# A change to a kernel

A Trainium2 kernel in raw Bass. Each change is traced through the code before it is run; then its result is given, and at the end why.

## The inputs

From the reference program:

~~~python
kernel_name = 'mk_gnn_resnorm_d2_gnn_r8_237d4e'
~~~

The reference program's inputs, by name, type and shape:

~~~text
x: float32 [6250, 128]
src: int32 [100000]
dst: int32 [100000]
edge_attr_3: float32 [100000, 3]
edge_weight: float32 [100000]
L0_gnn_W_lin: float32 [128, 128]
L0_gnn_Wf1: float32 [50, 128]
L0_gnn_bf1: float32 [128]
L0_gnn_Wf2: float32 [128, 128]
L0_gnn_bf2: float32 [128]
L0_gnn_Wm1: float32 [128, 128]
L0_gnn_bm1: float32 [128]
L0_gnn_Wm2: float32 [128, 128]
L0_gnn_bm2: float32 [128]
L1_gnn_W_up0: float32 [32, 32]
L1_gnn_W_up1: float32 [32, 32]
L1_gnn_mlp_w0: float32 [8, 64]
L1_gnn_mlp_b0: float32 [64]
L1_gnn_mlp_w1: float32 [64, 64]
L1_gnn_mlp_b1: float32 [64]
L1_gnn_mlp_w2: float32 [64, 128]
L1_gnn_mlp_b2: float32 [128]
L1_gnn_W_out0: float32 [64, 32]
L1_gnn_W_out1: float32 [64, 32]
~~~

## The kernel

This version passes the check below. Parts that the changes do not touch are left out, as marked.

~~~python
from contextlib import ExitStack
import math
import numpy as np
import concourse.bass as bass
from concourse import mybir
F32 = mybir.dt.float32
BF16 = mybir.dt.bfloat16
I32 = mybir.dt.int32
I16 = mybir.dt.int16
ALU = mybir.AluOpType
ACT = mybir.ActivationFunctionType
AXES = mybir.AxisListType
P = 128
HALF_CHUNKS = 4
HALF = HALF_CHUNKS * P
SLOTS = 4
# ... lines 17 to 22 stand in the diff
BESSEL = 8
MUL = 32
HIDDEN = 64
AVG_DEGREE = 16.0
SPREAD = 64
ROWS = RADIAL + BESSEL
FAR = 64.0
def padded_edges(edges):
    return -(-edges // (SLOTS * HALF)) * SLOTS * HALF
def pad_receiver(nodes):
    return -(-nodes // P) * P
class Counter:
    def __init__(self, eng=None, it=0):
        self.eng, self.it, self.known = eng, it, {}
    def value(self, scale, offset):
        if self.eng is None:
            return offset
        if (scale, offset) not in self.known:
            self.known[scale, offset] = self.eng.snap(self.it * scale + offset)
        return self.known[scale, offset]
class Half:
    def __init__(self, rel, count, counter=None):
        self.rel, self.count, self.counter = rel, count, counter or Counter()
        self.slot, self.pair_slot, self.parity = rel % SLOTS, rel // 2 % 2, rel % 2
    def real(self):
        return self.counter.eng is not None or 0 <= self.rel < self.count
    def before(self, k):
        return Half(self.rel - k, self.count, self.counter)
    def number(self, scale=1, plus=0):
        return self.counter.value(SLOTS * scale, self.rel * scale + plus)
    def upto(self, back=0):
        return self.counter.value(SLOTS, self.rel + 1 - back)
    def pair_upto(self, back=0):
        return self.counter.value(SLOTS // 2, self.rel // 2 + 1 - back)
    def pair(self):
        return self.counter.value(SLOTS // 2, self.rel // 2)
    def uses(self, scale, back=0):
        return self.counter.value(scale, (self.rel // SLOTS + 1 - back) * scale)
def wait(eng, sem, value):
    if not isinstance(value, int) or value > 0:
        eng.wait_ge(sem, value)
def for_halves(eng, iterations, step, behind):
    count = iterations * SLOTS
    peeled = min(2, iterations)
    for n in range(peeled * SLOTS):
        step(Half(n, count))
    if iterations > peeled:
        with eng.Fori(peeled, iterations) as it:
            counter = Counter(eng, it)
            for s in range(SLOTS):
                step(Half(s, count, counter))
# ... lines 74 to 109 stand in the diff
            step(back(0))
    for_units(eng, nodes, own, 0)
def build(nc, x, src, dst, edge_attr, edge_weight, W_lin, Wf1, bf1, Wf2, bf2, Wm1, bm1, Wm2, bm2,
          W_up0, W_up1, mlp_w0, mlp_b0, mlp_w1, mlp_b1, mlp_w2, mlp_b2, W_out0, W_out1, out, ctx):
    nodes, chans = x.shape
    edges = src.shape[0]
    iterations = edges // (SLOTS * HALF)
# ... lines 117 to 120 left out
    tiles = -(-nodes // P)
    last_unit = -(-nodes // (UNIT_TILES * P)) - 1
    width = tiles * P + P
    all_windows = width // WINDOW
    assert chans == P and pairs <= P and all_windows % 2 == 0
    def sb(name, shape, dt=F32):
        return ctx.enter_context(nc.sbuf_tensor(name, shape, dt))
    def sem(name):
        return ctx.enter_context(nc.semaphore(name))
    def sems(name, n):
        return [sem(f"{name}{i}") for i in range(n)]
    h_dram = nc.dram_tensor("h_table", (nodes, P), F32).ap()
    v_dram = nc.dram_tensor("up_table", (nodes, P), F32).ap()
    near_dram = nc.dram_tensor("near_lengths", (halves, HALF), F32).ap()
    emb_dram = nc.dram_tensor("radial_embedding", (pairs, 2 * BESSEL, HALF), F32).ap()
    x_sb = sb("x_sb", [P, tiles, P])
    sums = sb("sums", [P, 2, width])
    scratch = sums[:, 1, :]
    windows_iota = sb("windows_iota", [P, all_windows * WINDOW], I16)
    iota = sb("iota", [P, WINDOW])
    ident = sb("ident", [P, P])
    ones = sb("ones", [P, 1])
    ones_bf = sb("ones_bf", [3, P], BF16)
    eps = sb("eps", [P, 1])
# ... lines 145 to 156 left out
    cols = sb("cols", [P, 6])
    bf1_c, bf1_s, bm1_c, bm1_s, b0_c, b1_c = (cols[:, i:i + 1] for i in range(6))
# ... lines 159 to 189 left out
    h1 = sb("h1", [P, 2, HALF])
    h2 = sb("h2", [P, 2, HALF])
    msg_flat = msg[:, :, :, :].rearrange("p a b c -> p (a b c)")
    src_f, rel2 = msg_flat[0:pairs, 0:PAIR], msg_flat[0:pairs, PAIR:2 * PAIR]
    rel_f = rel2.rearrange("g (a b) -> g a b", b=HALF)
    def rows_of(like):
        return like[0:pairs, :, :].rearrange("p a b -> p (a b)")
    fits, beyond = rows_of(h1), rows_of(h2)
    unit_in = sb("unit_in", [P, 2, UNIT_TILES, P])
# ... lines 199 to 213 stand in the diff
    s_gathering = sem("s_gathering")
    s_pool = sem("s_pool")
    d_rows = sems("d_rows", 4)
    s_near, d_near = sem("s_near"), sem("d_near")
    d_wlin, d_weights, d_bias = sem("d_wlin"), sem("d_weights"), sem("d_bias")
    d_x, d_bases, d_up = sem("d_x"), sem("d_bases"), sem("d_up")
    d_bparts = sem("d_bparts")
    s_blocks = sem("s_blocks")
    s_dve = sem("s_dve")
    s_own = sem("s_own")
    s_wT, s_wTc = sem("s_wT"), sem("s_wTc")
    s_turn, s_turned = sem("s_turn"), sem("s_turned")
    s_act = sem("s_act")
    s_weights = sem("s_weights")
    s_flag, s_fits = sem("s_flag"), sem("s_fits")
    d_emb = sems("d_emb", 2)
    s_norm = sem("s_norm")
    def unit_sems(phase):
        by_dma = {k: sems(f"{phase}_{k}", 2) for k in ("loaded", "stored")}
        return by_dma | {k: sem(f"{phase}_{k}") for k in
                         ("normed", "turned", "copied", "product", "ready")}
    def dense_sems(phase):
        return {k: sem(f"{phase}_{k}") for k in
# ... lines 237 to 245 stand in the diff
        own = (("squared", "basis", "capped", "exped", "logged", "soft"),
               ("act1", "filt2", "act2", "dots", "scaled", "dot"))[layer]
        return by_dma | {k: sem(f"L{layer}_{k}") for k in
# ... lines 249 to 254 stand in the diff
    def by_chunk(tile_T, h):
        return tile_T[:, :, :].rearrange("p a b -> p (a b)")[:, at(h.number(HALF_CHUNKS), HALF_CHUNKS)]
    @block.gpsimd
    def _(pool):
        g = nc.gpsimd
        g.memset(ident[:], 0.0).then_inc(s_pool, 1)
        pool.wait_ge(s_pool, 1)
        g.affine_select(out=ident[:], in_=ident[:], compare_op=ALU.not_equal, fill=1.0, base=0,
# ... lines 263 to 271 left out
        constant(g.memset(eps[:], LN_EPS))
# ... lines 273 to 296 left out
        def table_stored(sm):
            for s in range(2):
                pool.wait_ge(sm["stored"][s], 16 * (last_unit // 2 + (s <= last_unit % 2)))
        def gather(sm, table):
            def step(h):
                if h.parity == 0:
                    wait(pool, sm["picked"], h.pair_upto())
                wait(pool, sm["msg"], h.upto(SLOTS))
                pool.sem_inc(s_gathering, 1)
                for j in range(HALF_CHUNKS):
                    pick = picks[:, h.pair_slot, (h.parity) * HALF_CHUNKS + j:
                                 (h.parity) * HALF_CHUNKS + j + 1]
                    pool.indirect_dma_start(sent[:, h.slot, j, :], None, table,
                                            bass.IndirectOffsetOnAxis(pick, 0))\
                        .then_inc(sm["landed"][h.slot], 16)
            for_halves(pool, iterations, step, 0)
        table_stored(table0)
        gather(L0, h_dram)
        pool.wait_ge(dense0["first"], last_unit + 1)
        pool.wait_ge(s_norm, 3)
        g.memset(sums[:, :, :], 0.0).then_inc(s_zeroed, 1)
# ... lines 318 to 320 left out
    def _(sp):
        sp.dma_start(src_i[:], src.rearrange("(g e) -> g e", e=PAIR)).then_inc(d_rows[0], 16)
        sp.dma_start(W_lin_sb[:], W_lin).then_inc(d_wlin, 16)
        def load_x(u):
            wait(sp, table0["turned"], u.upto(2))
            rows = x[at(u.tile(P), u.cols), :]
            sp.dma_start(unit_in[0:u.rows, u.slot, 0:u.tiles, :],
                         rows.rearrange("(t p) c -> p t c", p=u.rows))\
                .then_inc(table0["loaded"][u.slot], 16)
        each_unit(sp, nodes, load_x)
        sp.wait_ge(s_near, 1)
        sp.dma_start(near_dram.rearrange("(g a) e -> g (a e)", a=2), wt_rows[:]).then_inc(d_near, 16)
        sp.wait_ge(s_weights, 1)
        for part in range(3):
            sp.dma_start(bias3[part:part + 1, :, :], bparts[:, part, :])\
                .then_inc(d_bparts, 16)
        wt_halves = edge_weight.rearrange("(n e) -> n e", e=HALF)
        whole = nodes // P
        pieces = 4
        assert whole % pieces == 0
        def load_features(piece):
            n = whole // pieces
            some = slice(piece * n, (piece + 1) * n)
            rows = x[some.start * P:some.stop * P, :].rearrange("(t p) c -> p t c", p=P)
            sp.dma_start(x_sb[:, some, :], rows).then_inc(d_x, 16)
            if piece == 0 and nodes % P:
                sp.dma_start(x_sb[0:nodes % P, whole, :], x[whole * P:nodes, :]).then_inc(d_x, 16)
        def load_layer1_weights():
            sp.wait_ge(s_blocks, 1)
            for s in range(2):
                sp.dma_start(w0_sb[s * BESSEL:(s + 1) * BESSEL, s * HIDDEN:(s + 1) * HIDDEN], mlp_w0)\
                    .then_inc(d_up, 16)
                sp.dma_start(w1_sb[s * HIDDEN:(s + 1) * HIDDEN, s * HIDDEN:(s + 1) * HIDDEN], mlp_w1)\
                    .then_inc(d_up, 16)
                sp.dma_start(w2_sb[s * HIDDEN:(s + 1) * HIDDEN, :], mlp_w2).then_inc(d_up, 16)
            sp.dma_start(W_up_sb[0:MUL, 0:MUL], W_up0).then_inc(d_up, 16)
            for c in range(3):
                cs = slice(MUL * (c + 1), MUL * (c + 2))
                sp.dma_start(W_up_sb[MUL + c:P:3, cs], W_up1).then_inc(d_up, 16)
                sp.dma_start(W_out_in[cs, 0, :], W_out1[MUL:2 * MUL, :]).then_inc(d_up, 16)
                sp.dma_start(W_out_in[cs, 1, :], W_out1[0:MUL, :]).then_inc(d_up, 16)
            sp.dma_start(W_out_in[0:MUL, 0, :], W_out0[0:MUL, :]).then_inc(d_up, 16)
            sp.dma_start(W_out_in[0:MUL, 1, :], W_out0[MUL:2 * MUL, :]).then_inc(d_up, 16)
        def move_basis(h):
# ... lines 365 to 369 left out
            read, stored = h.upto(3), h.uses(32, 1)
            if h.real():
                wait(sp, d_emb[g], stored)
                wait(sp, L0["filt1"], read)
                for s in range(2):
                    first = s * SPREAD
                    sp.dma_start(basis[first:first + RADIAL, g, :],
                                 wt_halves[at(h.number(1, s), 1), :].broadcast_to([RADIAL, HALF]))\
                        .then_inc(L0["r_in"][g], 16)
                    sp.dma_start(basis[first + RADIAL:first + ROWS, g, :],
                                 near_dram[at(h.number(1, s), 1), :].broadcast_to([BESSEL, HALF]))\
                        .then_inc(L0["r_in"][g], 16)
            if b.real():
                g = b.pair_slot
                wait(sp, L0["basis"], b.pair_upto())
                for s in range(2):
                    sp.dma_start(emb_dram[at(pair_b, 1), s * BESSEL:(s + 1) * BESSEL, :]
# ... lines 387 to 389 left out
            if h.counter.eng is None and h.pair() < pieces:
# ... lines 391 to 393 left out
        sp.wait_ge(s_const, 9)
        sp.wait_ge(d_near, 16)
        for_halves(sp, iterations, move_basis, 2)
        def load_embedding(h):
            if h.parity:
                return
            g = h.pair_slot
            wait(sp, L1["filt1"], h.pair_upto(2))
            sp.dma_start(emb_in[:, g, :], emb_dram[at(h.pair(), 1), :, :].rearrange("a k e -> (a k) e"))\
                .then_inc(L1["r_in"][g], 16)
# ... lines 404 to 417 stand in the diff
        act.dma_start(dst_i[:], dst.rearrange("(g e) -> g e", e=PAIR)).then_inc(d_rows[1], 16)
        act.dma_start(attr, edge_attr.rearrange("(g e) c -> g (e c)", e=PAIR)).then_inc(d_rows[3], 16)
        act.dma_start(wt_rows[:], edge_weight.rearrange("(g e) -> g e", e=PAIR))\
            .then_inc(d_rows[2], 16)
        act.wait_ge(s_wT, 1)
        a.activation(W_linT[:], bank[6][:, 0:P], ACT.Copy).then_inc(s_wTc, 1)
        def copy_tables(sm, table, scale):
            def step(back):
                u, b = back(0), back(2)
                if u is not None:
                    wait(act, sm["turned"], u.upto())
                    wait(act, sm["product"], u.upto(2))
                    a.activation(unit_T[:, u.slot, 0:u.cols], bank[u.slot][:, 0:u.cols], ACT.Copy)\
                        .then_inc(sm["copied"], 1)
                if b is not None:
                    wait(act, sm["product"], b.upto())
                    wait(act, sm["stored"][b.slot], b.uses(16, 1))
                    rows_b = unit_out[0:b.rows, b.slot, 0:b.tiles, :]
                    a.activation(rows_b, quads[2 + b.slot][0:b.rows, 0:b.tiles, :], ACT.Copy,
                                 scale=scale).then_inc(sm["ready"], 1)
                    wait(act, sm["ready"], b.upto())
                    rows = table[at(b.tile(P), b.cols), :].rearrange("(t p) c -> p t c", p=b.rows)
                    act.dma_start(rows, rows_b).then_inc(sm["stored"][b.slot], 16)
            for_units(act, nodes, step, 2)
        copy_tables(table0, h_dram, 1.0)
        act.wait_ge(s_norm, 1)
        a.activation(norm, norm, ACT.Sqrt).then_inc(s_norm, 1)
        a.preload_act_table_set("natural_log_exp_and_others")
        def pick(sm, h):
            for s in range(2):
                wait(act, sm["landed"][h.slot + s], h.uses(64, 1))
            cols2 = srcT[:, :, :].rearrange("p a b -> p (a b)")[:, at(h.number(HALF_CHUNKS), 2 * HALF_CHUNKS)]
            a.activation(picks[:, h.pair_slot, :], cols2, ACT.Copy)\
                .then_inc(sm["picked"], 1)
        def make_basis(h):
            g = h.pair_slot
            used = slice(0, SPREAD + ROWS)
            rows = basis[used, g, :]
            wait(act, L0["r_in"][g], h.uses(64))
            a.activation(rows, rows, ACT.Square, bias=neg_centers[used, :])\
                .then_inc(L0["squared"], 1)
            wait(act, L0["squared"], h.pair_upto())
            a.activation(rows, rows, ACT.Exp, scale=exp_scale[used, :], bias=exp_bias[used, :])\
                .then_inc(L0["basis"], 1)
        def soft_log(sm, parity, n, cols_n, use):
            wait(act, sm["capped"], use)
            tile_ = soft[:, parity, 0:cols_n]
            a.activation(tile_, tile_, ACT.Exp).then_inc(sm[n[0]], 1)
            wait(act, sm[n[0]], use)
            a.activation(tile_, tile_, ACT.Ln, scale=0.5, bias=half_const[:, :])\
# ... lines 468 to 472 left out
            b = h.before(2)
            if b.real():
                soft_log(L0, b.parity, ("exped", "logged"), HALF, b.upto())
        act.wait_ge(s_turned, 2)
        act.wait_ge(s_weights, 1)
        for_halves(act, iterations, layer0, 2)
# ... lines 479 to 488 stand in the diff
                pick(L1, h)
                g = h.pair_slot
                wait(act, L1["filt1"], h.pair_upto())
                wait(act, L1["filt2"], h.pair_upto(2))
                a.activation(h1[:, g, :], bank[0][:], ACT.Silu, bias=b0_c).then_inc(L1["act1"], 1)
            if h.parity == 1:
                b = h.before(1)
                if b.real():
                    g = b.pair_slot
                    wait(act, L1["filt2"], b.pair_upto())
                    wait(act, L1["filt"], b.upto(3))
# ... lines 500 to 513 stand in the diff
        pe.wait_ge(s_ident, 1)
        pe.wait_ge(d_wlin, 16)
        t_.transpose(bank[6][:, 0:P], W_lin_sb[:], ident[:]).then_inc(s_wT, 1)
        turns = [0]
        def turn_rows(rows):
            if turns[0] >= 2:
                pe.wait_ge(s_turned, turns[0] - 1)
            for j, r in enumerate(rows):
                last = t_.transpose(quads[6 + turns[0] % 2][:, j, 0:pairs], r,
                                    ident[0:pairs, 0:pairs])
            last.then_inc(s_turn, 1)
# ... lines 525 to 539 left out
        def turn_unit(sm, u):
            if sm is table0:
                wait(pe, sm["loaded"][u.slot], u.uses(16))
# ... lines 543 to 545 left out
            for t in range(u.tiles):
                last = t_.transpose(bank[u.slot][:, t * P:t * P + u.rows],
                                    unit_in[0:u.rows, u.slot, t, :], ident[0:u.rows, 0:u.rows])
            last.then_inc(sm["turned"], 1)
        def product_unit(sm, u, weight):
            wait(pe, sm["copied"], u.upto())
            wait(pe, sm["ready"], u.upto(2))
            for t in range(u.tiles):
                last = t_.matmul(quads[2 + u.slot][0:u.rows, t, :],
                                 unit_T[:, u.slot, t * P:t * P + u.rows], weight[:],
                                 start=True, stop=True)
            last.then_inc(sm["product"], 1)
        def tables(sm, weight):
            def step(back):
                if back(0) is not None:
                    turn_unit(sm, back(0))
                if back(1) is not None:
                    product_unit(sm, back(1), weight)
            for_units(pe, nodes, step, 1)
# ... lines 565 to 568 left out
        t_.matmul(bank[6][0:1, 0:1], fits_row[:], ones[0:pairs, :], start=True, stop=True)\
            .then_inc(s_flag, 1)
        def products(out_bank, n_tiles, rows, lhs, weight, which):
            for j in range(n_tiles):
                t_.matmul(out_bank[0:rows, j, :], lhs(j), weight, start=(j == 0), stop=False,
                          skip_group_check=True)
            return t_.matmul(out_bank[0:rows, 0:n_tiles, :], ones_bf[:, 0:rows],
                             bias3[:, which:which + 1, :].broadcast_to([3, n_tiles, P]),
                             start=False, stop=True, skip_group_check=True)
        def window_sums(sm, h, outputs):
# ... lines 579 to 581 left out
            wait(pe, sm["added"], b.upto())
            ps = winps[p][:, :].rearrange("p (k n) -> p k n", n=WINDOW)
            for k in range(outputs):
                for j in range(HALF_CHUNKS):
                    last = t_.matmul(ps[:, k, :], msg[:, p, j, k * P:(k + 1) * P],
                                     onehot[:, p, j, :], start=(j == 0),
                                     stop=(j == HALF_CHUNKS - 1))
            last.then_inc(sm["window"], 1)
        def every_window(sm, ev, h, outputs):
            p = h.parity
            first = h.number(all_windows // 2)
            with pe.Fori(1, all_windows // 2 + 1) as i:
                use = pe.snap(i + first)
                wait(pe, sm["msg"], h.upto())
                for q in range(2):
                    ps = winps[q][:, :].rearrange("p (k n) -> p k n", n=WINDOW)
                    pe.wait_ge(ev["onehot"][q], use)
                    pe.wait_ge(ev["added"][q], use)
                    for k in range(outputs):
                        for j in range(HALF_CHUNKS):
                            last = t_.matmul(ps[:, k, :], msg[:, p, j, k * P:(k + 1) * P],
                                             onehot[:, q, j, :], start=(j == 0),
                                             stop=(j == HALF_CHUNKS - 1))
                    last.then_inc(ev["window"][q], 1)
        def hidden0(h):
# ... lines 607 to 610 left out
            rows = slice(p * SPREAD, p * SPREAD + RADIAL)
            t_.matmul(filtA[h.slot][:, :], Wf1_sb[rows, :], basis[rows, g, :], start=True, stop=True)\
                .then_inc(L0["filt1"], 1)
        def filter0(h):
# ... lines 615 to 618 left out
            products(filtB[p], HALF_CHUNKS, P, lambda j: hid[:, p, j * P:(j + 1) * P], Wf2_sb[:], 0)\
                .then_inc(L0["filt"], 1)
        def hidden1(h):
            g = h.pair_slot
            wait(pe, L1["r_in"][g], h.uses(16))
            b = h.before(2)
            wait(pe, L1["act1"], b.pair_upto())
            t_.matmul(bank[0][:, :], w0_sb[:], emb_in[:, g, :], start=True, stop=True)\
                .then_inc(L1["filt1"], 1)
        def second1(h):
# ... lines 629 to 632 left out
            t_.matmul(bank[1][:, :], w1_sb[:], h1[:, g, :], start=True, stop=True)\
                .then_inc(L1["filt2"], 1)
        def filter1(h):
# ... lines 636 to 639 left out
            rows = slice(p * HIDDEN, (p + 1) * HIDDEN)
            products(filtB[p], HALF_CHUNKS, P, lambda j: h2[rows, g, j * P:(j + 1) * P],
# ... lines 642 to 673 left out
        def tables_read(sm):
            pe.wait_ge(sm["ready"], last_unit + 1)
# ... lines 676 to 684 left out
        def dense_first(u):
            n = u.cols
            wait(pe, dense0["hidden"], u.upto(2))
            t_.matmul(filtA[u.slot][:, 0:n], Wm1_sb[:], sums[:, 0, at(u.tile(P), n)],
                      start=True, stop=True).then_inc(dense0["first"], 1)
        def dense_second(u):
            wait(pe, dense0["added"], u.upto(2))
            wait(pe, dense0["hidden"], u.upto())
            products(filtB[u.slot], u.tiles, u.rows,
                     lambda t: hid[:, u.slot, t * P:t * P + u.rows], Wm2_sb[:], 1)\
                .then_inc(dense0["second"], 1)
        def dense(back):
            if back(0) is not None:
                dense_first(back(0))
            if back(2) is not None:
                dense_second(back(2))
        pe.wait_ge(L0["added"], halves)
        for_units(pe, nodes, dense, 2)
        pe.wait_ge(d_up, 16 * 18)
        tables(table1, W_up_sb)
        tables_read(table1)
        flag = pe.value_load(sorted_flag[0:1, 0:1], min_val=0, max_val=1)
        with pe.If(flag):
# ... lines 708 to 724 stand in the diff
        steps = [0]
        def then(ins):
            steps[0] += 1
            ins.then_inc(s_own, 1)
            dve.wait_ge(s_own, steps[0])
        turned = [0]
        def copy_turn(tile_T):
            for j in (0, 4):
                turned[0] += 1
                dve.wait_ge(s_turn, turned[0])
                v.tensor_copy(tile_T[:, :, j:j + 4].rearrange("p g j -> p j g"),
                              quads[6 + (turned[0] - 1) % 2][:, :, 0:pairs]).then_inc(s_turned, 1)
        for w_sb in (w0_sb, w1_sb, W_up_sb, W_outA, W_outB):
            last = v.memset(w_sb[:], 0.0)
        last.then_inc(s_blocks, 1)
# ... lines 740 to 746 left out
        v.tensor_tensor(rel_f, d3, d3[:, :, 0:1].broadcast_to([pairs, 2, HALF]),
                        ALU.subtract).then_inc(s_dve, 1)
# ... lines 749 to 753 left out
        then(v.tensor_scalar(beyond, wt_rows[:], 1.0, FAR, ALU.is_gt, ALU.mult))
        v.scalar_tensor_tensor(out=wt_rows[:], in0=wt_rows[:], scalar=0.0, in1=beyond, op0=ALU.max,
                               op1=ALU.add).then_inc(s_near, 1)
        dve.wait_ge(s_turned, 12)
        raw = dirT[:, :, :, :].rearrange("p g j c -> p (g j c)")
        then(v.tensor_tensor(squares, raw, raw, ALU.mult))
        v.tensor_reduce(norm, squares.rearrange("p (e c) -> p e c", c=3), AXES.X, ALU.add)\
            .then_inc(s_norm, 1)
        then(v.tensor_scalar(fits, rel2, 0.0, None, ALU.is_ge))
        then(v.scalar_tensor_tensor(out=fits, in0=rel2, scalar=float(WINDOW), in1=fits,
                                    op0=ALU.is_lt, op1=ALU.mult))
        then(v.scalar_tensor_tensor(out=fits, in0=dst_f[:], scalar=float(nodes), in1=fits,
                                    op0=ALU.is_ge, op1=ALU.max))
        v.tensor_reduce(fits_row[:], fits, AXES.X, ALU.min).then_inc(s_fits, 1)
        then(v.memset(sums[:, 0, :], 0.0))
        dve.wait_ge(s_const, 9)
        delta = np.float32(CUTOFF) / np.float32(RADIAL - 1)
        number = neg_centers
        then(v.tensor_scalar(is_radial[:], number[:], float(RADIAL), None, ALU.is_lt))
        then(v.tensor_scalar(is_bessel[:], number[:], float(RADIAL), None, ALU.is_ge))
        then(v.tensor_scalar(exp_bias[:], number[:], -float(RADIAL), -1.0 / (BESSEL - 1), ALU.add,
                             ALU.mult))
        then(v.tensor_tensor(exp_bias[:], exp_bias[:], is_bessel[:], ALU.mult))
        then(v.scalar_tensor_tensor(out=number[:], in0=number[:], scalar=-float(delta),
                                    in1=is_radial[:], op0=ALU.mult, op1=ALU.mult))
        then(v.tensor_tensor(neg_centers[:], number[:], exp_bias[:], ALU.add))
        then(v.tensor_scalar(exp_bias[:], is_bessel[:], 0.5 * math.log(BESSEL), None, ALU.mult))
        then(v.tensor_scalar(exp_scale[:], is_radial[:], -float(1.0 / (2.0 * delta * delta)), None,
                             ALU.mult))
        then(v.scalar_tensor_tensor(out=exp_scale[:], in0=is_bessel[:],
                                    scalar=-0.5 * (BESSEL - 1) ** 2, in1=exp_scale[:],
                                    op0=ALU.mult, op1=ALU.add))
        dve.wait_ge(d_bias, 16 * 9)
        then(v.tensor_scalar(bf1_s, bf1_c, -math.log(2.0), None, ALU.add))
        then(v.tensor_scalar(bm1_s, bm1_c, -math.log(2.0), None, ALU.add))
        b_all = brow[:, :, :].rearrange("a b c -> a (b c)")
        r_all = brest[:, :, :].rearrange("a b c -> a (b c)")
        then(v.tensor_copy(bparts[:, 0, :], b_all))
        then(v.tensor_tensor(r_all, b_all, bparts[:, 0, :], ALU.subtract))
        then(v.tensor_copy(bparts[:, 1, :], r_all))
        then(v.tensor_tensor(r_all, r_all, bparts[:, 1, :], ALU.subtract))
# ... lines 795 to 799 left out
        then(v.tensor_scalar(norm, norm, 1e-12, None, ALU.add))
        then(v.reciprocal(norm, norm))
        v.tensor_tensor(raw.rearrange("p (e c) -> p e c", c=3), raw.rearrange("p (e c) -> p e c", c=3),
                        norm.rearrange("p (e a) -> p e a", a=1).broadcast_to([P, all_chunks, 3]),
                        ALU.mult).then_inc(s_norm, 1)
# ... lines 805 to 813 left out
        def add_window(sm, h, outputs, base):
# ... lines 815 to 817 left out
            wait(dve, sm["added"], b.upto())
            here = sums[:, 0:outputs, at(base, WINDOW)]
            v.tensor_tensor(here, here, ps[:, 0:outputs, :], ALU.add).then_inc(sm["added"], 1)
        def cap0(h):
# ... lines 822 to 825 left out
            v.tensor_scalar(soft[:, p, :], filtA[h.slot][:, :], bf1_c, EXP_CAP, ALU.add, ALU.min)\
# ... lines 827 to 835 left out
        def msg0(h):
            p = h.parity
            wait(dve, L0["filt"], h.upto())
            wait(dve, L0["landed"][h.slot], h.uses(64))
# ... lines 840 to 843 left out
        def msg1(h):
# ... lines 845 to 851 left out
            wait(dve, L1["landed"][h.slot], h.uses(64))
            v.tensor_tensor(dots[:, p], vec, dirs, ALU.mult).then_inc(L1["dots"], 1)
# ... lines 854 to 873 left out
        def loop_layer(step, lag):
# ... lines 875 to 882 left out
            peeled = min(2, iterations)
            def steps_of(halves_, first, values):
                for i, h in enumerate(halves_):
                    step(h, values[i + first] if i + first >= 0 else None)
            for it in range(peeled):
# ... lines 888 to 890 left out
            if iterations > peeled:
                with dve.Fori(peeled, iterations) as it:
                    counter = Counter(dve, it)
                    values = load_bases(counter.value(SLOTS, -lag), SLOTS)
                    steps_of([Half(s, count, counter) for s in range(SLOTS)], 0, values)
# ... lines 896 to 915 left out
        def every_window(sm, ev, h, outputs):
            first = h.number(all_windows // 2)
# ... lines 918 to 927 left out
            with dve.Fori(1, all_windows // 2 + 1) as i:
# ... lines 929 to 933 left out
                for q in range(2):
                    ps = winps[q][:, :].rearrange("p (k n) -> p k n", n=WINDOW)
                    here = sums[:, 0:outputs, bass.ds(i * (2 * WINDOW) + (q - 2) * WINDOW, WINDOW)]
                    dve.wait_ge(ev["window"][q], more)
                    v.tensor_tensor(here, here, ps[:, 0:outputs, :], ALU.add)\
                        .then_inc(ev["added"][q], 1)
            dve.sem_inc(sm["window"], 1)
            dve.wait_ge(ev["added"][1], h.number(all_windows // 2, all_windows // 2 + 1))
            dve.sem_inc(sm["added"], 1)
# ... lines 943 to 955 left out
        with dve.Else():
            for q in range(2):
                dve.sem_inc(every[0]["window"][q], 1)
                dve.sem_inc(every[0]["added"][q], 1)
            for_halves(dve, iterations, layer0_any, 0)
        def norm_stats(sm, u, moved):
            rows = slice(0, u.rows)
            here = x_sb[rows, at(u.tile(), u.tiles), :]
            v.tensor_tensor(here, filtB[u.slot][rows, 0:u.tiles, :], here, ALU.add)\
                .then_inc(sm["added"], 1)
            wait(dve, sm["added"], u.upto())
            dve.sem_inc(s_measuring, 1)
            for t in range(u.tiles):
                last = v.bn_stats(stats[rows, u.slot, t, :],
                                  x_sb[rows, at(u.tile(1, t), 1), :].rearrange("p a c -> p (a c)"))
            last.then_inc(sm["stats"], 1)
            wait(dve, sm["stats"], u.upto())
            v.tensor_scalar(all_stats[rows, at(u.tile(), u.tiles), :], stats[rows, u.slot, 0:u.tiles],
                            1.0, None, ALU.mult).then_inc(moved, 1)
        def dense(back):
            u = back(0)
            if u is not None:
                n = u.cols
                wait(dve, dense0["hidden"], u.upto(2))
                wait(dve, dense0["first"], u.upto())
                v.tensor_scalar(soft[:, u.slot, 0:n], filtA[u.slot][:, 0:n], bm1_c, EXP_CAP,
                                ALU.add, ALU.min).then_inc(dense0["capped"], 1)
            u = back(1)
            if u is not None:
                n = u.cols
                wait(dve, dense0["soft_l"], u.upto())
                wait(dve, dense0["second"], u.upto(2))
                v.scalar_tensor_tensor(out=hid[:, u.slot, 0:n], in0=filtA[u.slot][:, 0:n],
                                       scalar=bm1_s, in1=soft[:, u.slot, 0:n], op0=ALU.add,
# ... lines 990 to 996 stand in the diff
        for k, w_sb in enumerate((W_outA, W_outB)):
            v.tensor_scalar(w_sb[0:MUL, 0:MUL], W_out_in[0:MUL, k, :], out_scale, None, ALU.mult)
            for c in range(3):
                cs = slice(MUL * (c + 1), MUL * (c + 2))
                last = v.tensor_scalar(w_sb[cs, MUL + c:P:3], W_out_in[cs, k, :],
                                       out_scale * (root3 if k else 1.0), None, ALU.mult)
        last.then_inc(s_weights, 1)
# ... lines 1004 to 1030 stand in the diff
            for t in range(u.tiles):
                last = normalise(u, unit_in[rows, u.slot, t, :], t)
            last.then_inc(table1["normed"], 1)
            wait(dve, table1["normed"], u.upto())
            v.tensor_scalar(x_sb[rows, at(u.tile(), u.tiles), :],
                            unit_in[rows, u.slot, 0:u.tiles, :], 1.0, None, ALU.mult)
        each_unit(dve, nodes, norm_rows)
        dve.wait_ge(s_zeroed, 1)
        flag = dve.value_load(sorted_flag[0:1, 0:1], min_val=0, max_val=1)
        with dve.If(flag):
            loop_layer(layer1, 6)
        with dve.Else():
            for q in range(2):
# ... lines 1044 to 1061 stand in the diff
    x = np.ascontiguousarray(inputs["x"])
    nodes = x.shape[0]
    edges = inputs["src"].shape[0]
    more = padded_edges(edges) - edges
    arrays = {"x": x}
    for name, fill in (("src", 0), ("dst", pad_receiver(nodes)), ("edge_attr_3", 0),
                       ("edge_weight", 0)):
# ... lines 1069 to 1085 left out
~~~

## The check

Each version is built for the chip and then run in the instruction-level simulator with its race detector on. The run must end, and the outputs must be finite and agree with the reference within bounds. A version can fail by a data race, a semaphore race, a deadlock, NaN or inf, wrong values, a read of memory that it has not written, or a refusal by the build. The simulator fills memory that was never written with NaN and refuses most reads of bytes that still belong to an earlier tile.

## Change 1, to the kernel above

~~~diff
--- before.py
+++ after.py
@@ -17,6 +17,7 @@
 PAIR = 2 * HALF
 WINDOW = 128
 UNIT_TILES = 4
+WIDE = 4
 LN_EPS = 1e-5
 EXP_CAP = 40.0
 RADIAL, CUTOFF = 50, 5.0
@@ -74,36 +75,37 @@
     for n in range(count, count + behind):
         step(Half(n, count))
 class Unit:
-    def __init__(self, rel, tiles, rows, counter=None):
+    def __init__(self, rel, tiles, rows, group, counter=None):
         self.rel, self.tiles, self.rows, self.counter = rel, tiles, rows, counter or Counter()
-        self.slot = rel % 2
+        self.group, self.slot, self.wide_slot = group, rel % 2, rel % group
         self.cols = tiles * P if rows == P else rows
     def upto(self, back=0):
-        return self.counter.value(2, self.rel + 1 - back)
+        return self.counter.value(self.group, self.rel + 1 - back)
     def uses(self, scale, back=0):
-        return self.counter.value(scale, (self.rel // 2 + 1 - back) * scale)
+        return self.counter.value(scale, (self.rel // self.group + 1 - back) * scale)
     def tile(self, scale=1, plus=0):
-        return self.counter.value(2 * UNIT_TILES * scale, self.rel * UNIT_TILES * scale + plus)
-def fixed_unit(number, nodes):
+        return self.counter.value(self.group * UNIT_TILES * scale,
+                                  self.rel * UNIT_TILES * scale + plus)
+def fixed_unit(number, nodes, group):
     if number < 0 or number * UNIT_TILES * P >= nodes:
         return None
     left = nodes - number * UNIT_TILES * P
     tiles = min(UNIT_TILES, -(-left // P))
     assert tiles == 1 or left >= tiles * P
-    return Unit(number, tiles, min(P, left))
-def for_units(eng, nodes, step, behind):
-    whole = nodes // (UNIT_TILES * P) // 2
+    return Unit(number, tiles, min(P, left), group)
+def for_units(eng, nodes, step, behind, group=2):
+    whole = nodes // (UNIT_TILES * P) // group
     units = -(-nodes // (UNIT_TILES * P))
-    peeled = min(2, whole)
-    for n in range(2 * peeled):
-        step(lambda k: fixed_unit(n - k, nodes))
+    peeled = min(4 // group, whole)
+    for n in range(group * peeled):
+        step(lambda k: fixed_unit(n - k, nodes, group))
     if whole > peeled:
         with eng.Fori(peeled, whole) as it:
             counter = Counter(eng, it)
-            for s in range(2):
-                step(lambda k: Unit(s - k, UNIT_TILES, P, counter))
-    for n in range(2 * whole, units + behind):
-        step(lambda k: fixed_unit(n - k, nodes))
+            for s in range(group):
+                step(lambda k: Unit(s - k, UNIT_TILES, P, group, counter))
+    for n in range(group * whole, units + behind):
+        step(lambda k: fixed_unit(n - k, nodes, group))
 def each_unit(eng, nodes, step):
     def own(back):
         if back(0) is not None:
@@ -199,15 +201,20 @@
     unit_T = sb("unit_T", [P, 2, UNIT_TILES * P])
     unit_out = sb("unit_out", [P, 2, UNIT_TILES, P])
     stage = sent[:, :, :, :].rearrange("p (s k) j c -> p s k (j c)", k=2)
-    stats = sb("stats", [P, 2, UNIT_TILES, 6])
+    rows_out = [h[:, q, :].rearrange("p (t c) -> p t c", c=P) for h in (h1, h2) for q in range(2)]
+    stats = sb("stats", [P, WIDE, UNIT_TILES, 6])
     all_stats = sb("all_stats", [P, tiles, 6])
     moments = sb("moments", [P, 3, tiles])
     rstd = sb("rstd", [P, tiles])
+    mean_var = sb("mean_var", [P, WIDE, UNIT_TILES, 2])
+    inverse = sb("inverse", [P, WIDE, UNIT_TILES])
+    offset = sb("offset", [P, WIDE, UNIT_TILES])
     bank = [ctx.enter_context(nc.psum_tensor(f"bank{i}", [P, HALF], F32)) for i in range(8)]
     quads = [b[:, :].rearrange("p (j c) -> p j c", j=4) for b in bank]
     filtA = [bank[i] for i in (0, 1, 6, 7)]
     filtB = quads[2:4]
     winps = bank[4:6]
+    outps = quads[2:6]
     s_const = sem("s_const")
     s_ident = sem("s_ident")
     s_measuring = sem("s_measuring")
@@ -237,9 +244,10 @@
                 ("staged", "first", "capped", "soft_e", "soft_l", "hidden", "second", "added", "stats")}
     table0, table1 = unit_sems("tab0"), unit_sems("tab1")
     dense0, dense1 = dense_sems("den0"), dense_sems("den1")
-    s_var, s_rstd = sems("s_var", 2), sems("s_rstd", 2)
-    s_out = sems("s_out", 2)
-    s_ynorm = sem("s_ynorm")
+    s_var, s_rstd = sem("s_var"), sem("s_rstd")
+    s_out = sems("s_out", WIDE)
+    norm1 = {k: sem(f"norm1_{k}") for k in
+             ("begun", "stats", "moments", "log", "inverse", "dve", "act")}
     s_zeroed = sem("s_zeroed")
     def edge_sems(layer):
         by_dma = {"r_in": sems(f"L{layer}_r_in", 2), "landed": sems(f"L{layer}_landed", SLOTS)}
@@ -249,6 +257,8 @@
                          ("picked", "filt1", "filt", "msg", "window", "added") + own}
     L0, L1 = edge_sems(0), edge_sems(1)
     every = [{k: sems(f"every{n}_{k}", 2) for k in ("onehot", "window", "added")} for n in range(2)]
+    def act_from(u):
+        return u.tiles - u.tiles // 2
     block = ctx.enter_context(nc.Block())
     def at(start, size):
         return slice(start, start + size) if isinstance(start, int) else bass.ds(start, size)
@@ -404,14 +414,21 @@
         for s in range(2):
             sp.wait_ge(d_emb[s], 32 * iterations)
         for_halves(sp, iterations, load_embedding, 0)
-        def store_out(u):
-            wait(sp, s_ynorm, u.upto())
+        def store_out(back):
+            u = back(0)
+            if u is None:
+                return
+            for by in ("dve", "act"):
+                wait(sp, norm1[by], u.upto())
             rows = out[at(u.tile(P), u.cols), :]
             sp.dma_start(rows.rearrange("(t p) c -> p t c", p=u.rows),
-                         unit_out[0:u.rows, u.slot, 0:u.tiles, :]).then_inc(s_out[u.slot], 16)
-        each_unit(sp, nodes, store_out)
-        for s in range(2):
-            sp.wait_ge(s_out[s], 16 * (last_unit // 2 + (s <= last_unit % 2)))
+                         rows_out[u.wide_slot][0:u.rows, 0:u.tiles, :])\
+                .then_inc(s_out[u.wide_slot], 16)
+        for s in range(WIDE):
+            sp.sem_inc(s_out[s], 16)
+        for_units(sp, nodes, store_out, 0, WIDE)
+        for s in range(WIDE):
+            sp.wait_ge(s_out[s], 16 * (1 + last_unit // WIDE + (s <= last_unit % WIDE)))
     @block.scalar
     def _(act):
         a = nc.scalar
@@ -479,10 +496,8 @@
         def dense_log(u):
             soft_log(dense0, u.slot, ("soft_e", "soft_l"), u.cols, u.upto())
         each_unit(act, nodes, dense_log)
-        def root(i):
-            act.wait_ge(s_var[i], last_unit + 2)
-            a.activation(rstd[:], moments[:, 1, :], ACT.Sqrt, bias=eps[:, :]).then_inc(s_rstd[i], 1)
-        root(0)
+        act.wait_ge(s_var, last_unit + 2)
+        a.activation(rstd[:], moments[:, 1, :], ACT.Sqrt, bias=eps[:, :]).then_inc(s_rstd, 1)
         copy_tables(table1, v_dram, 1.0 / math.sqrt(MUL))
         def layer1(h):
             if h.parity == 0 and h.real():
@@ -500,14 +515,38 @@
                     a.activation(h2[:, g, :], bank[1][:], ACT.Silu, bias=b1_c)\
                         .then_inc(L1["act2"], 1)
         for_halves(act, iterations, layer1, 0)
-        def stage_sums(u):
-            wait(act, dense1["second"], u.upto(2))
-            n = u.cols
-            a.activation(stage[:, u.slot, :, 0:n], sums[:, :, at(u.tile(P), n)], ACT.Copy)\
-                .then_inc(dense1["staged"], 1)
+        def finish(back):
+            u, r, f = back(0), back(2), back(3)
+            if u is not None:
+                wait(act, dense1["second"], u.upto(2))
+                n = u.cols
+                a.activation(stage[:, u.slot, :, 0:n], sums[:, :, at(u.tile(P), n)], ACT.Copy)\
+                    .then_inc(dense1["staged"], 1)
+            if r is not None:
+                rows, q = slice(0, r.rows), slice(0, r.tiles)
+                wait(act, norm1["moments"], r.upto())
+                inv = inverse[rows, r.wide_slot, q]
+                a.activation(inv, mean_var[rows, r.wide_slot, q, 1], ACT.Ln, bias=eps[rows, :])\
+                    .then_inc(norm1["log"], 1)
+                wait(act, norm1["log"], r.upto())
+                a.activation(inv, inv, ACT.Exp, scale=-0.5).then_inc(norm1["inverse"], 1)
+            if f is not None:
+                rows = slice(0, f.rows)
+                wait(act, norm1["dve"], f.upto())
+                wait(act, s_out[f.wide_slot], f.uses(16))
+                for t in range(act_from(f), f.tiles):
+                    last = a.activation(rows_out[f.wide_slot][rows, t, :],
+                                        outps[f.wide_slot][rows, t, :], ACT.Identity,
+                                        scale=inverse[rows, f.wide_slot, t:t + 1],
+                                        bias=offset[rows, f.wide_slot, t:t + 1])
+                if act_from(f) < f.tiles:
+                    last.then_inc(norm1["act"], 1)
+                else:
+                    wait(act, norm1["act"], f.upto(1))
+                    act.sem_inc(norm1["act"], 1)
+        a.preload_act_table_set("natural_log_exp_and_others")
         act.wait_ge(L1["added"], halves)
-        each_unit(act, nodes, stage_sums)
-        root(1)
+        for_units(act, nodes, finish, 3, WIDE)
     @block.tensor
     def _(pe):
         t_ = nc.tensor
@@ -708,17 +747,24 @@
             for_halves(pe, iterations, layer1, 5)
         with pe.Else():
             for_halves(pe, iterations, layer1_any, 0)
-        def outputs(u):
+        def outputs(back):
+            u = back(0)
+            if u is None:
+                return
             wait(pe, dense1["staged"], u.upto())
-            wait(pe, dense1["added"], u.upto(2))
+            wait(pe, norm1["dve"], u.upto(WIDE))
+            wait(pe, norm1["act"], u.upto(WIDE))
             for t in range(u.tiles):
                 for k, w in enumerate((W_outA, W_outB)):
-                    last = t_.matmul(filtB[u.slot][0:u.rows, t, :],
+                    last = t_.matmul(outps[u.wide_slot][0:u.rows, t, :],
                                      stage[:, u.slot, k, t * P:t * P + u.rows], w[:],
-                                     start=(k == 0), stop=(k == 1))
+                                     start=(t == k == 0), stop=False, skip_group_check=True)
             last.then_inc(dense1["second"], 1)
+            t_.matmul(outps[u.wide_slot][0:u.rows, 0:u.tiles, :], ident[0:u.rows, 0:u.rows],
+                      x_sb[0:u.rows, at(u.tile(), u.tiles), :], start=False, stop=True,
+                      skip_group_check=True).then_inc(dense1["added"], 1)
         pe.wait_ge(s_weights, 2)
-        each_unit(pe, nodes, outputs)
+        for_units(pe, nodes, outputs, 0, WIDE)
     @block.vector
     def _(dve):
         v = nc.vector
@@ -990,7 +1036,7 @@
                                        op1=ALU.max).then_inc(dense0["hidden"], 1)
             if back(3) is not None:
                 wait(dve, dense0["second"], back(3).upto())
-                norm_stats(dense0, back(3), s_var[0])
+                norm_stats(dense0, back(3), s_var)
         dve.wait_ge(d_up, 16 * 18)
         out_scale = 1.0 / (math.sqrt(2 * MUL) * AVG_DEGREE)
         root3 = math.sqrt(3.0)
@@ -1004,27 +1050,25 @@
         dve.wait_ge(d_x, 16 * (4 + bool(nodes % P)))
         then(v.memset(all_stats[:], 0.0))
         for_units(dve, nodes, dense, 3)
-        def invert(i):
-            mean, var, diff = (moments[:, m, :] for m in range(3))
-            even, odd = all_stats[:, :, 1], all_stats[:, :, 4]
-            dve.wait_ge(s_var[i], last_unit + 1)
-            then(v.tensor_tensor(mean, even, odd, ALU.add))
-            then(v.tensor_scalar(mean, mean, 0.5, None, ALU.mult))
-            then(v.tensor_tensor(diff, even, mean, ALU.subtract))
-            then(v.tensor_tensor(diff, diff, diff, ALU.mult))
-            then(v.tensor_tensor(var, all_stats[:, :, 2], all_stats[:, :, 5], ALU.add))
-            v.scalar_tensor_tensor(out=var, in0=var, scalar=1.0 / P, in1=diff, op0=ALU.mult,
-                                   op1=ALU.add).then_inc(s_var[i], 1)
-            dve.wait_ge(s_rstd[i], 1)
-            v.reciprocal(rstd[:], rstd[:]).then_inc(s_rstd[i], 1)
-            dve.wait_ge(s_rstd[i], 2)
+        mean, var, diff = (moments[:, m, :] for m in range(3))
+        even, odd = all_stats[:, :, 1], all_stats[:, :, 4]
+        dve.wait_ge(s_var, last_unit + 1)
+        then(v.tensor_tensor(mean, even, odd, ALU.add))
+        then(v.tensor_scalar(mean, mean, 0.5, None, ALU.mult))
+        then(v.tensor_tensor(diff, even, mean, ALU.subtract))
+        then(v.tensor_tensor(diff, diff, diff, ALU.mult))
+        then(v.tensor_tensor(var, all_stats[:, :, 2], all_stats[:, :, 5], ALU.add))
+        v.scalar_tensor_tensor(out=var, in0=var, scalar=1.0 / P, in1=diff, op0=ALU.mult,
+                               op1=ALU.add).then_inc(s_var, 1)
+        dve.wait_ge(s_rstd, 1)
+        v.reciprocal(rstd[:], rstd[:]).then_inc(s_rstd, 1)
+        dve.wait_ge(s_rstd, 2)
         def normalise(u, target, t):
             rows = slice(0, u.rows)
             col = u.tile(1, t)
             return v.tensor_scalar(target, x_sb[rows, at(col, 1), :].rearrange("p a c -> p (a c)"),
                                    moments[rows, 0, at(col, 1)],
                                    rstd[rows, at(col, 1)], ALU.subtract, ALU.mult)
-        invert(0)
         def norm_rows(u):
             rows = slice(0, u.rows)
             wait(dve, table1["turned"], u.upto(2))
@@ -1044,18 +1088,33 @@
                 dve.sem_inc(every[1]["window"][q], 1)
                 dve.sem_inc(every[1]["added"][q], 1)
             for_halves(dve, iterations, layer1_any, 0)
-        def residual1(u):
-            wait(dve, dense1["second"], u.upto())
-            norm_stats(dense1, u, s_var[1])
-        each_unit(dve, nodes, residual1)
-        invert(1)
-        def finish(u):
-            rows = slice(0, u.rows)
-            wait(dve, s_out[u.slot], u.uses(16, 1))
-            for t in range(u.tiles):
-                last = normalise(u, unit_out[rows, u.slot, t, :], t)
-            last.then_inc(s_ynorm, 1)
-        each_unit(dve, nodes, finish)
+        def finish(back):
+            u, f = back(0), back(1)
+            if u is not None:
+                rows, w = slice(0, u.rows), u.wide_slot
+                wait(dve, dense1["added"], u.upto())
+                dve.sem_inc(norm1["begun"], 1)
+                for t in range(u.tiles):
+                    last = v.bn_stats(stats[rows, w, t, :], outps[w][rows, t, :])
+                last.then_inc(norm1["stats"], 1)
+                wait(dve, norm1["stats"], u.upto())
+                dve.sem_inc(norm1["begun"], 1)
+                for t in range(u.tiles):
+                    last = v.bn_aggr(mean_var[rows, w, t, :], stats[rows, w, t, :])
+                last.then_inc(norm1["moments"], 1)
+            if f is not None:
+                rows, w, q = slice(0, f.rows), f.wide_slot, slice(0, f.tiles)
+                wait(dve, norm1["inverse"], f.upto())
+                v.scalar_tensor_tensor(out=offset[rows, w, q], in0=mean_var[rows, w, q, 0],
+                                       scalar=-1.0, in1=inverse[rows, w, q], op0=ALU.mult,
+                                       op1=ALU.mult)
+                wait(dve, s_out[w], f.uses(16))
+                for t in range(act_from(f)):
+                    last = v.tensor_scalar(rows_out[w][rows, t, :], outps[w][rows, t, :],
+                                           mean_var[rows, w, t, 0:1], inverse[rows, w, t:t + 1],
+                                           ALU.subtract, ALU.mult)
+                last.then_inc(norm1["dve"], 1)
+        for_units(dve, nodes, finish, 1, WIDE)
 def kernel(**inputs):
     import concourse.bacc as bacc
     from concourse.bass_utils import run_bass_kernel_spmd
~~~

### Trace

1. The hunks in order.
- `WIDE = 4` is added.
- `Unit`, `fixed_unit` and `for_units` take `group`. `wide_slot = rel % group`, counts scale by `group`, and the peel is `min(4 // group, whole)`.
- Buffers: `rows_out` (four views of `h1`, `h2`), `stats` widened to 4 slots, new `mean_var`, `inverse`, `offset`, and `outps = quads[2:6]` (banks 2 to 5).
- Semaphores: `s_var` and `s_rstd` become single, `s_out` becomes four, `s_ynorm` goes, and seven `norm1` semaphores arrive. `act_from` splits tiles.
- SP: `store_out` reads `rows_out`, and `s_out` is pre-incremented by 16.
- ACT: one `root` goes inline. The new `finish` stages sums, computes Ln/Exp and normalises the upper tiles.
- PE: `outputs` uses four banks and adds `x_sb` through `ident`.
- DVE: the first `invert` goes inline. `residual1`, `invert(1)` and the old `finish` give way to `bn_stats`, `bn_aggr`, `offset` and the lower tiles.

2. Does `group=2` behave as before? `upto` gives scale 2, `uses` gives `rel // 2`, `tile` gives `2 * UNIT_TILES * scale`, and the peel is `min(2, whole)`. All are identical, so `copy_tables`, `dense` and `each_unit` are unchanged.

3. `group=4`, taking 20 units (whole = 5) as an example: the peel covers n = 0..3, the Fori covers it = 1..4, and the tail is n = 20 up to 20 + behind. In ACT at it=1, s=0, `back(3)` is `Unit(-3)`, which is unit 1. Its `wide_slot` is -3 % 4 = 1, `upto` is 4 - 2 = 2, and `uses(16)` is 16·1 + (-1+1)·16 = 16. All are right for unit 1. At it=3, s=3, the unit is 12: slot 0, `uses(16)` = 48 + 16 = 64, which is the pre-increment plus three stores (units 0, 4, 8). The lag of 3 never reaches back past the peel. The tail with n = 20..22 flushes units 17..19 for `f`, since `fixed_unit` yields None for n ≥ 20.

4. Can the new waits form a cycle? ACT step n stages n after `second` of n-2, then needs `moments` of n-2, then `dve` of n-3. DVE step n needs `added` n, then `inverse` n-1. PE n needs `staged` n, and `dve` and `act` of n-4.
- `moments` n-2 comes at DVE step n-2, which is preceded by its f = n-4 at step n-3 and f = n-3 only afterwards.
- `inverse` n-3 was issued at ACT step n-1, so DVE step n-2 can finish its `f` and `dve` n-3 arrives for ACT step n.
- PE n needs `act` n-4, from ACT step n-1, before the stage of n.

Every arrow points to an earlier step, so there is no cycle.

5. `s_out`: does the pre-increment permit an early pass? SP runs `sem_inc(s_out[s], 16)` before any store. The first use waits 16 and the second 32. A store to a slot is issued only after `norm1["dve"]` and `norm1["act"]` for that unit, and both engines have passed their `s_out` wait by then when they have something to write. So no second DMA on that semaphore is in flight beside the first. If the last unit has a single tile, ACT writes nothing but still waits. The final wait, 16·(1 + last_unit//4 + (s <= last_unit % 4)), counts the initial 16. The Trainium skill's DMA page advises that a DMA semaphore be 0 at its first DMA use, and here it is 16. The arithmetic stays in multiples of 16, and the sum of increments per wait is unambiguous. Whether a builder objects is not shown, so a little risk remains.

6. PSUM written bits in `outputs`: `start=(t == k == 0)` is true only for the first matmul of the bank. The PSUM page of the Trainium skill says that it clears the whole bank over the written quadrants. For t=1, k=0 the bits are clear and the product overwrites; for k=1 it accumulates. The identity product then covers `0:u.tiles` with `start=False`, where every bit is set, so it adds x. Its free size is 4·128 = 512 fp32, exactly one bank. For a one-tile remainder, K = M = `u.rows` and only rows that exist are read. The result is correct.

7. Bank collisions. PE n writes bank 2 + n%4 after `dve` and `act` of n-4. DVE reads it after `added` n. ACT reads it only after `dve` n, which is incremented by the last DVE read of that bank. So ACT and DVE never meet in one bank, and PE returns only after both. The earlier users of banks 2 to 5 are the layer-1 filters and window sums. PE waits for `staged`, which ACT issues after `act.wait_ge(L1["added"], halves)`, and that follows the last window's read on DVE. These accesses are ordered.

8. `x_sb` is newly read by PE. Its last write is in `norm_rows`, `v.tensor_scalar(x_sb[...], ...)`, with no increment of its own. Does PE see it? Later DVE instructions raise `L1["added"]`, ACT waits for that, and PE waits for ACT's `staged`. DVE's queue is strict FIFO by the skill, and a later held-back increment follows the write: in the sorted branch by the add itself, in the other by the wait on `ev["added"][1]` before `sem_inc`. The chain closes.

9. `rows_out` over `h1` and `h2`: the last layer-1 readers are PE's `second1` and `filter1`, before `L1["msg"]` and `added`. ACT's writes follow its wait on `added`. DVE's follow `inverse`, issued by ACT after the same wait. The views hold 512 columns split as 4×128, and DVE takes tiles 0..1 and ACT 2..3, which are disjoint.

10. Small buffers.
- `stats` is written and then read after `wait(dve, norm1["stats"], ...)`.
- `mean_var` is read by ACT after `moments` and by DVE after `inverse`, which follows `moments`.
- `inverse`: Ln and Exp are separated by `norm1["log"]`. Reuse by unit r comes after ACT has already waited for `dve` of r-4 (it has passed r-2 at least), and ACT's own reads are covered by `norm1["act"]` of r-4, which PE waits for before `added` of r; DVE waits for that before `moments` of r, and ACT waits for `moments` of r before its Ln.
- `offset` has no increment of its own, but `last.then_inc(norm1["dve"], 1)` is a later instruction on the FIFO DVE queue, and ACT waits for it. Rewriting slot w for f follows `inverse` f from ACT step f+2, after ACT's reads for f-4 at step f-1.

Nothing is read unwritten.

11. Operands. DVE's `tensor_scalar` has one PSUM tensor and two fp32 `[P,1]` scalars. `scalar_tensor_tensor` reads two SBUF tensors starting at partition 0. `bn_aggr` takes one 6-value record holding both halves, the layout that `all_stats[:, :, 1]`, `4`, `2` and `5` imply. ACT's `Identity` with scale `inverse` and bias `-mean*inverse` matches DVE's (x - mean)·inverse. Ln and Exp share `natural_log_exp_and_others`, and Copy is filler in every set; the skill names identity as filler too.

12. ACT with a one-tile unit: `act_from` = 1, so the loop is empty and `last` is unused. ACT waits `norm1["act"]` for the previous units and then calls `sem_inc`, keeping the increments ordered. With 3 tiles, DVE has 2 and ACT 1.

13. Removed work: `s_var` reaches last_unit+1 from `norm_stats` and one more from the variance. ACT waits last_unit+2, and `s_rstd` goes 1 then 2. No visible wait remains on `s_ynorm`, `s_var[1]` or `dense1["stats"]`. SBUF growth is 192 + 128 + 64 + 64 = 448 bytes per partition; six more semaphores are used. The SBUF total cannot be formed from the printed lines.

14. Weighing: no failure was found. The riskiest new access is PE's read of `x_sb`, closed by `act.wait_ge(L1["added"], halves)` followed by `staged`. Next is the non-zero start of `s_out`, whose counts balance. The forecast is a pass.

Verdict before the run: it passes the check (chance of passing: 82 in 100).

### Result

The version passed the check.

## Why change 1 passed

A near version failed with a data race:

~~~text
PsumBankConflict: PSUM bank conflict (core 0): Activation READ(bank2) and the earlier DVE READ(bank2) both use PSUM bank 2, partitions 0-31, and nothing orders them: the earlier instruction is DVE instruction #2795 and engine Activation is only synchronized with DVE instructions through #2793.
[cut]
~~~

From that version to this one:

~~~diff
--- before.py
+++ after.py
@@ -248,5 +248,5 @@
     s_out = sems("s_out", WIDE)
     norm1 = {k: sem(f"norm1_{k}") for k in
-             ("begun", "stats", "moments", "log", "inverse", "offset", "dve", "act")}
+             ("begun", "stats", "moments", "log", "inverse", "dve", "act")}
     s_zeroed = sem("s_zeroed")
     def edge_sems(layer):
@@ -533,5 +533,5 @@
             if f is not None:
                 rows = slice(0, f.rows)
-                wait(act, norm1["offset"], f.upto())
+                wait(act, norm1["dve"], f.upto())
                 wait(act, s_out[f.wide_slot], f.uses(16))
                 for t in range(act_from(f), f.tiles):
@@ -543,4 +543,5 @@
                     last.then_inc(norm1["act"], 1)
                 else:
+                    wait(act, norm1["act"], f.upto(1))
                     act.sem_inc(norm1["act"], 1)
         a.preload_act_table_set("natural_log_exp_and_others")
@@ -1107,5 +1108,5 @@
                 v.scalar_tensor_tensor(out=offset[rows, w, q], in0=mean_var[rows, w, q, 0],
                                        scalar=-1.0, in1=inverse[rows, w, q], op0=ALU.mult,
-                                       op1=ALU.mult).then_inc(norm1["offset"], 1)
+                                       op1=ALU.mult)
                 wait(dve, s_out[w], f.uses(16))
                 for t in range(act_from(f)):
~~~

The easiest place to break is the shared output bank: DVE normalises the lower tiles of `outps[w]` and ACT the upper tiles of the same bank. `wait(act, norm1["dve"], f.upto())` keeps it right, because `norm1["dve"]` is raised by `last.then_inc(norm1["dve"], 1)` on DVE's final `tensor_scalar` of the unit.

The near version waited on `norm1["offset"]` instead, raised by the `scalar_tensor_tensor` that computes `offset`, before those PSUM reads. The message says so: ACT reads bank2, partitions 0-31, while DVE #2795 reads it, and ACT is synchronised only through #2793. Likely #2793 is that `scalar_tensor_tensor` and #2795 a `tensor_scalar` on the bank.

The deciding rule is in the message and in the Trainium skill's PSUM page: two engines in one bank and quadrant must be ordered, reads against reads included, even at disjoint columns. Tile-disjoint halves therefore do not help. By that page the near version would raise a collision on a chip if the reads overlap (not run).

The wait added before `act.sem_inc(norm1["act"], 1)` keeps that increment behind the earlier activations' increments; the message does not concern it.

The trace in hindsight. The forecast was right, and step 7 decided it: ACT reads a bank "only after `dve` n, which is incremented by the last DVE read of that bank". Step 12 rightly covers the ordered `sem_inc`.

One false statement, step 4: "Every arrow points to an earlier step". DVE step n-2 waits for `inverse` n-3, issued at ACT step n-1, a higher number. There is still no cycle, since ACT step n-1 needs DVE only through step n-3.

The result settles, for the checker, the doubts about the `s_out` start at 16 and the space total. Steps 7 to 9 rest partly on left-out layer-1 lines.

To carry over. When two engines split the tiles of one PSUM bank, check that the second engine waits on the first engine's last access to the bank, not on an earlier instruction that merely produced its operand; reads against reads count.
